# A change to a kernel

A Trainium2 kernel in raw Bass. Each change is traced through the code before it is run; then its result is given, and at the end why.

## The inputs

From the reference program:

~~~python
kernel_name = 'mk_sandwich_d1_jaxref_r4_da72ca'
_drawn_inputs = setup_inputs
def setup_inputs(seed: int=0):
    np.random.seed(seed)
    _w = jnp.asarray
    def _L0_attn_setup():
        import jax, jax.numpy as jnp
        import numpy as np
        DIM = 256
        DIM_HEAD = 64
        HEADS = DIM // DIM_HEAD
        B, N = (2, 512)
        LN_EPS = 1e-05
        RMS_EPS = 1e-08
        def _rmsnorm(x, gamma):
            d = x.shape[-1]
            norm = jnp.linalg.norm(x, axis=-1, keepdims=True) * d ** (-0.5)
            return x / jnp.maximum(norm, RMS_EPS) * gamma
        def _layernorm(x, gamma, beta):
            mu = jnp.mean(x, axis=-1, keepdims=True)
            var = jnp.var(x, axis=-1, keepdims=True)
            return (x - mu) * jax.lax.rsqrt(var + LN_EPS) * gamma + beta
        key = jax.random.key(seed)
        ks = jax.random.split(key, 8)
        s = DIM ** (-0.5)
        return {'x': jax.random.normal(ks[0], (B, N, DIM), dtype=jnp.float32), 'ln_gamma': jnp.ones((DIM,), jnp.float32), 'ln_beta': jnp.zeros((DIM,), jnp.float32), 'q_gamma': jnp.ones((DIM_HEAD,), jnp.float32), 'k_gamma': jnp.ones((DIM_HEAD,), jnp.float32), 'w_q': jax.random.normal(ks[1], (DIM, DIM), jnp.float32) * s, 'w_k': jax.random.normal(ks[2], (DIM, DIM), jnp.float32) * s, 'w_v': jax.random.normal(ks[3], (DIM, DIM), jnp.float32) * s, 'w_o': jax.random.normal(ks[4], (DIM, DIM), jnp.float32) * s, 'b_o': jnp.zeros((DIM,), jnp.float32)}
    _L0_attn_in = _L0_attn_setup()
    def _L0_ffn_setup():
        import jax, jax.numpy as jnp
        import numpy as np
        B, S, H, E = (2, 2048, 256, 8)
        SCALE = 0.5
        key = jax.random.key(seed)
        k1, k2 = jax.random.split(key)
        x = jax.random.normal(k1, (B, S, H), dtype=jnp.float32)
        gate_w = jax.random.normal(k2, (E, H), dtype=jnp.float32) * 0.02
        coeff = SCALE * (1.0 + 0.05 * jnp.arange(E, dtype=jnp.float32))
        expert_w = coeff[:, None, None] * jnp.eye(H, dtype=jnp.float32)
        return {'x': x, 'gate_w': gate_w, 'expert_w': expert_w}
    _L0_ffn_in = _L0_ffn_setup()
    _d = {'L0_attn_x': _L0_attn_in['x'], 'L0_attn_ln_gamma': _L0_attn_in['ln_gamma'], 'L0_attn_ln_beta': _L0_attn_in['ln_beta'], 'L0_attn_q_gamma': _L0_attn_in['q_gamma'], 'L0_attn_k_gamma': _L0_attn_in['k_gamma'], 'L0_attn_w_q': _L0_attn_in['w_q'], 'L0_attn_w_k': _L0_attn_in['w_k'], 'L0_attn_w_v': _L0_attn_in['w_v'], 'L0_attn_w_o': _L0_attn_in['w_o'], 'L0_attn_b_o': _L0_attn_in['b_o'], 'L0_ffn_gate_w': _L0_ffn_in['gate_w'], 'L0_ffn_expert_w': _L0_ffn_in['expert_w']}
    _x0 = _d['L0_attn_x']
    _d['L0_attn_x'] = jax.random.normal(jax.random.fold_in(jax.random.key(seed), 1), (2, 2048, 256), dtype=_x0.dtype)
    del _x0
    return _d
def setup_inputs(seed=0):
    import zlib
    import numpy as np
    out = dict(_drawn_inputs(seed))
    spreads = {'L0_attn_ln_gamma': (1.0, 0.2),
     'L0_attn_ln_beta': (0.0, 0.1),
     'L0_attn_q_gamma': (1.0, 0.2),
     'L0_attn_k_gamma': (1.0, 0.2),
     'L0_attn_b_o': (0.0, 0.1)}
    factors = {}
    for name, (base, spread) in spreads.items():
        noise = np.random.default_rng([zlib.crc32(name.encode()), seed]).standard_normal(out[name].shape)
        drawn = base * np.exp(spread * noise) if base else spread * noise
        out[name] = jnp.asarray(drawn.astype(out[name].dtype))
    for name, factor in factors.items():
        out[name] = (out[name] * factor).astype(out[name].dtype)
    return out
~~~

## The kernel

This version passes the check below. Parts that the changes do not touch are left out, as marked.

~~~python
import math
from contextlib import ExitStack
import concourse.bass as bass
from concourse import mybir
def build(nc, x, wqkvT, woT, weT, wgT, ln_gamma, ln_beta, q_gamma, k_gamma, b_o, out):
    f32, f32r, f16, u32 = mybir.dt.float32, mybir.dt.float32r, mybir.dt.float16, mybir.dt.uint32
    ALU, ACT, AX = mybir.AluOpType, mybir.ActivationFunctionType, mybir.AxisListType
    P = 128
    NB, N, D = x.shape
    DH = q_gamma.shape[0]
    H = D // DH
    KH = D // P
    NE = wgT.shape[1]
    NT = N // P
    TG = 4
    NG = NT // TG
    QB = 1024
    NQB = N // QB
    QT = QB // P
    BANK = 512
    STEPS = NQB * NT
    LAG = 4
    NEF, NEP = 4, 4
# ... lines 24 to 30 stand in the diff
    TOP = 10.5
    nc.disable_value_cache = True
    with ExitStack() as ctx:
        def sb(name, shape, dt):
            return ctx.enter_context(nc.sbuf_tensor(name, shape, dt))
        def sem(name):
            return ctx.enter_context(nc.semaphore(name))
        x_all = sb("x_all", [P, NT, D], f32)
        wqkv_h, wqkv_l = (sb(n, [P, KH, 3 * D], f32r) for n in ("wqkv_h", "wqkv_l"))
        wo_h, wo_l = (sb(n, [P, KH, D], f32r) for n in ("wo_h", "wo_l"))
        we_h, we_l = (sb(n, [P, KH, NE * D], f32r) for n in ("we_h", "we_l"))
        wg_h, wg_l = (sb(n, [P, KH, NE], f32r) for n in ("wg_h", "wg_l"))
# ... lines 43 to 45 left out
        attn = sb("attn", [P, H * NQB * QT, DH], f32)
# ... lines 47 to 50 left out
        y_h, y_l = (sb(n, [P, KH, TG * P], f32r) for n in ("y_h", "y_l"))
        n_h, n_l = (sb(n, [P, KH, TG * P], f32r) for n in ("n_h", "n_l"))
        e_f32 = e_f[:, :, :].rearrange("p s n -> p (s n)")
        y_f = e_f32[:, 0:KH * TG * P].rearrange("p (k n) -> p k n", k=KH)
        sq = [e_f32[:, (2 + i) * 2 * D:(3 + i) * 2 * D] for i in range(2)]
        e_l16 = e_l[:, :, :].rearrange("p s n -> p (s n)")
        qk_n = [e_l16[:, i * 4 * D:(i + 1) * 4 * D].bitcast(f32) for i in range(2)]
        e_h16 = e_h[:, :, :].rearrange("p s n -> p (s n)")
        xhat = e_h16[:, 0:2 * TG * D].bitcast(f32).rearrange("p (t d) -> p t d", d=D)
        qk_s = [a[:, 2048:2048 + 6 * H * DH].rearrange("p (h c) -> p h c", h=2 * H)
                for a in (e_h16, e_l16)]
        q_sq = e_h16[:, 3584:3584 + 2 * D].bitcast(f32)
# ... lines 63 to 71 stand in the diff
        gam, bet = (sb(n, [P, KH], f32) for n in ("gam", "bet"))
        gam_row, bet_row = (e_f32[:, i * D:(i + 1) * D] for i in range(2))
        bo_row = sb("bo_row", [P, D], f32)
        qg_row, kg_row = (sb(n, [P, DH], f32) for n in ("qg_row", "kg_row"))
        gq = sb("gq", [P, DH], f32)
# ... lines 77 to 79 left out
        mv = sb("mv", [P, TG, 2], f32)
        var, sd, rs = (sb(n, [P, TG], f32) for n in ("var", "sd", "rs"))
# ... lines 82 to 87 left out
        nbias = sb("nbias", [P, H], f32)
        rl = sb("rl", [P, H, NT], f32)
        gs = sb("gs", [P, TG, NE], f32)
        gm = sb("gm", [P, TG], f32)
        hot = sb("hot", [P, TG, NE], f32)
# ... lines 93 to 99 stand in the diff
        ps_S = [bank(0, 2), bank(2, 2)]
        ps_O = bank(4, 4).rearrange("p (b c) -> p b c", c=BANK)[:, :, 0:2 * VW].rearrange(
            "p b (q c) -> p b q c", c=VW)
        ps_T = bank(0, 2).rearrange("p (k c) -> p k c", k=KH)
        ps_QK = [bank(2), bank(3)]
        ps_V = [bank(4)[:, 0:D], bank(5)[:, 0:D]]
        ps_TQ = bank(6).bitcast(f16)[:, 0:H * P]
        ps_TK = bank(7).bitcast(f16)[:, 0:2 * H * P]
# ... lines 108 to 114 stand in the diff
        raw_wqkv = raw_q[:, 0:KH * 3 * D].rearrange("p (k n) -> p k n", k=KH)
        raw_wo = raw_q[:, KH * 3 * D:KH * 4 * D].rearrange("p (k n) -> p k n", k=KH)
        raw_wg = sb("raw_wg", [P, KH, NE], f32)
        CQ, CESC, CV, CIV = (c_[:, i:i + 1] for i in range(4))
        tmp = [c_[:, i:i + 1] for i in range(4, 16)]
        owned = {}
        def sems(owner, names, first=2):
            made = [sem("s_" + n) for n in names.split()]
            owned.setdefault(owner, []).extend((m, first) for m in made)
            return made
        def start_of(s):
            return next((first for group in owned.values() for m, first in group if m is s), 0)
        def wait(eng, s, value):
            eng.wait_ge(s, value + start_of(s))
        def start_up(eng, owner):
            for s, first in owned.get(owner, []):
# ... lines 131 to 149 stand in the diff
            ap = ap.unsqueeze(axis)
            shape = list(ap.shape)
            shape[axis] = n
            return ap.to_broadcast(shape)
        def groups(eng, body):
            body(0, first=True)
            with eng.Fori(1, NG - 1) as gi:
                body(gi)
            body(NG - 1, last=True)
        class Chain:
            def __init__(self, eng, s, per):
                self.eng, self.s, self.per = eng, s, per
            def begin(self, g, n=0):
                self.g, self.n = g, n
            def link(self, ins):
                ins.then_inc(self.s, 1)
# ... lines 166 to 174 left out
        def _(sp):
            sp.dma_start(x_all[:, 0:TG, :], x_d[:, 0:TG, :]).then_inc(s_x, 16)
            sp.dma_start(raw_wqkv, wqkvT.rearrange("(k p) n -> p k n", p=P)).then_inc(s_wq, 16)
            sp.dma_start(raw_wo, woT.rearrange("(k p) n -> p k n", p=P)).then_inc(s_wq, 16)
            with sp.Fori(1, NG) as gi:
                wait(sp, s_x, gi * 16)
                sp.dma_start(x_all[:, bass.ds(gi * TG, TG), :], x_d[:, bass.ds(gi * TG, TG), :]).then_inc(s_x, 16)
            def store(b, gi):
                g = b * NG + gi
                wait(sp, s_fin, g + 1)
                sp.dma_start(out_d[:, bass.ds(g * TG, TG), :], x_all[:, bass.ds(gi * TG, TG), :]).then_inc(s_out, 16)
            with sp.Fori(0, NB - 1) as b:
                with sp.Fori(0, NG) as gi:
# ... lines 188 to 191 left out
                    sp.dma_start(x_all[:, bass.ds(gi * TG, TG), :], x_d[:, bass.ds((g + NG) * TG, TG), :]).then_inc(s_x, 16)
# ... lines 193 to 196 left out
        def _(pool):
# ... lines 198 to 201 left out
            for e in range(NE):
                pool.memset(rank[:, e:e + 1], float(NE - e)).then_inc(s_rank, 1)
            for i in range(2 * H):
                pool.memset(rcol[:, i:i + 1], 1.0 if i < H else 1.0 / KSCALE).then_inc(s_rank, 1)
            pool.memset(v_mm[:, :, DH:DH + 1], 1.0).then_inc(s_ones, 1)
# ... lines 207 to 211 left out
            with pool.Fori(0, NB) as b:
                with pool.Fori(0, NG) as gi:
                    for t in range(TG):
# ... lines 215 to 218 left out
                        pool.tensor_tensor(qv, qv, spread(gq[:, :], 1, H), ALU.mult).then_inc(s_qg, 1)
                        wait(pool, s_qg, n + 1)
                        wait(pool, s_qs, n)
                        pool.tensor_tensor(q_sq[:, :], qn, qn, ALU.mult).then_inc(s_q2, 1)
                with pool.Fori(0, H * NQB) as u:
                    unit = b * H * NQB + u
# ... lines 225 to 272 stand in the diff
            start_up(act, "act")
            for col, src in ((gam, ln_gamma), (bet, ln_beta)):
                for k in range(KH):
                    act.dma_start(col[:, k:k + 1], src[k * P:(k + 1) * P].rearrange("(p o) -> p o", o=1)).then_inc(s_small, 16)
            for dst, src in ((gam_row, ln_gamma), (bet_row, ln_beta), (bo_row, b_o), (qg_row, q_gamma), (kg_row, k_gamma)):
                act.dma_start(dst[:, :], src.partition_broadcast(P)).then_inc(s_small, 16)
# ... lines 279 to 281 left out
            act.activation(wqkv_h[:, :, :], raw_wqkv, ACT.Copy).then_inc(s_wh, 1)
            act.activation(wo_h[:, :, :], raw_wo, ACT.Copy).then_inc(s_wh, 1)
            wait(act, s_small, 160)
            act.activation(wg_h[:, :, :], raw_wg[:, :, :], ACT.Copy).then_inc(s_wh, 1)
            act.activation(xhat[:, 0:KH, :], raw_wqkv[:, :, 2 * D:3 * D], ACT.Square, accum_out=part[:, 0:1]).then_inc(s_prepA, 1)
            act.activation(sq[0][:, 0:D], gam_row[:, :], ACT.Square, accum_out=part[:, 1:2]).then_inc(s_prepA, 1)
            act.activation(sq[0][:, D:2 * D], bet_row[:, :], ACT.Square, accum_out=part[:, 2:3]).then_inc(s_prepA, 1)
            wait(act, s_we, 16)
            act.activation(we_h[:, :, :], raw_we, ACT.Copy).then_inc(s_wh, 1)
            wait(act, s_prep, 6)
            act.activation(tmp[7], tmp[6], ACT.Sqrt).then_inc(s_prepA, 1)
            with act.Fori(0, NB) as b:
# ... lines 294 to 296 left out
                def affine(g, dst, done):
                    for k in range(KH):
                        act.activation(dst[:, k, :], ps_T[:, k, :], ACT.Identity, bias=bet[:, k:k + 1],
                                       scale=gam[:, k:k + 1]).then_inc(done, 1)
# ... lines 301 to 326 left out
                def a_act(gi, first=False, last=False):
                    g = b * NG + gi
                    for t in range(TG):
                        n, at = g * TG + t, gi * TG + t
# ... lines 331 to 351 left out
                act.activation(nm[:, 0:H], bank(0)[:, 0:H], ACT.Sqrt).then_inc(s_mx, 1)
                wait(act, s_nb, 2 * b + 2)
                def exp_step(hh, h, k):
                    s = hh * STEPS + k
                    wait(act, s_S, s + 1)
                    if not (isinstance(h, int) and k < NEF):
                        wait(act, s_El, s - NEF + 1)
                    act.activation(e_f[:, k % NEF, :], ps_S[k % 2], ACT.Exp, bias=bias_of(h), scale=CESC).then_inc(s_E, 1)
                    j = k - 1
                    if j in ACT_H:
                        if not (isinstance(h, int) and j < NEP):
                            wait(act, s_PV, s - NEP)
                        wait(act, s_E, s)
                        act.activation(e_h[:, j % NEP, :], e_f[:, j % NEF, :], ACT.Copy).then_inc(s_EhA, 1)
                def bias_of(h):
                    return nbias[:, h:h + 1] if isinstance(h, int) else nbias[:, bass.ds(h, 1)]
                def head_act(b, h):
                    hh = b * H + h
                    for k in range(STEPS):
                        exp_step(hh, h, k)
# ... lines 372 to 409 stand in the diff
            wait(dve, s_prepP, 1)
            wait(dve, s_prepA, 3)
            dve.tensor_scalar(tmp[4], part[:, 1:2], float(D), None, ALU.mult).then_inc(s_prep, 1)
            wait(dve, s_prep, 1)
            dve.tensor_tensor(tmp[5], tmp[4], part[:, 2:3], ALU.add).then_inc(s_prep, 1)
            wait(dve, s_prep, 2)
            dve.tensor_scalar(tmp[8], bank(0)[:, 0:1], 2.0, None, ALU.mult).then_inc(s_prep, 1)
            wait(dve, s_prep, 3)
            dve.tensor_tensor(tmp[9], tmp[5], tmp[8], ALU.mult).then_inc(s_prep, 1)
# ... lines 419 to 421 left out
            dve.tensor_scalar(tmp[6], tmp[10], 2.0 ** -28, None, ALU.mult).then_inc(s_prep, 1)
            wait(dve, s_small, 160)
            dve.tensor_tensor(gq[:, :], qg_row[:, :], kg_row[:, :], ALU.mult).then_inc(s_prep, 1)
            wait(dve, s_prep, 7)
            dve.tensor_reduce(tmp[0], gq[:, :], AX.X, ALU.max, apply_absolute_value=True).then_inc(s_prep, 1)
            wait(dve, s_prep, 8)
            dve.tensor_scalar(tmp[1], tmp[0], 1e-30, 1.0 / QMAX, ALU.max, ALU.mult).then_inc(s_prep, 1)
# ... lines 429 to 439 left out
            dve.tensor_scalar(CESC, tmp[3], 1.0 / (KSCALE * math.sqrt(DH)), None, ALU.mult).then_inc(s_prep, 1)
            wait(dve, s_prep, 16)
            dve.tensor_scalar(gq[:, :], gq[:, :], CQ, None, ALU.mult).then_inc(s_const, 1)
            for i, (w, hi, lo) in enumerate(((raw_wqkv, wqkv_h, wqkv_l), (raw_wo, wo_h, wo_l), (raw_wg[:, :, :], wg_h, wg_l), (raw_we, we_h, we_l))):
                wait(dve, s_wh, i + 1)
                dve.tensor_tensor(lo[:, :, :], w, hi[:, :, :].bitcast(f32), ALU.subtract).then_inc(s_ws, 1)
            ln_a = Chain(dve, s_dve, 2 * TG + 1)
            qk_a = Chain(dve, s_dq, 2)
            with dve.Fori(0, NB) as b:
# ... lines 449 to 504 left out
                def a_dve(gi, first=False, last=False):
                    g = b * NG + gi
                    for t in range(TG):
                        n, at = g * TG + t, gi * TG + t
# ... lines 509 to 536 left out
                dve.tensor_scalar(nbias[:, :], nm[:, 0:H], CESC, None, ALU.mult).then_inc(s_nb, 1)
                wait(dve, s_nb, 2 * b + 1)
                dve.tensor_scalar(nbias[:, :], nbias[:, :], -KSCALE * math.sqrt(DH), TOP, ALU.mult, ALU.add).then_inc(s_nb, 1)
                def parts(hh, h, k):
                    s = hh * STEPS + k
                    if not (isinstance(h, int) and k < NEP):
                        wait(dve, s_PV, s - NEP + 1)
                    if k in ACT_H:
                        wait(dve, s_EhA, hh * len(ACT_H) + act_h(k) + 1)
                    else:
                        wait(dve, s_E, s + 1)
                        dve.tensor_copy(e_h[:, k % NEP, :], e_f[:, k % NEF, :]).then_inc(s_EhD, 1)
                        wait(dve, s_EhD, hh * (STEPS - len(ACT_H)) + k - act_h(k) + 1)
                    dve.tensor_tensor(e_l[:, k % NEP, :], e_f[:, k % NEF, :], e_h[:, k % NEP, :], ALU.subtract).then_inc(s_El, 1)
                def move_out(unit):
                    wait(dve, s_PV, unit * NT + NT)
                    wait(dve, s_sum, unit)
# ... lines 554 to 566 left out
                wait(dve, s_sum, b * H * NQB + H * NQB)
                dve.reciprocal(rl[:, :, :], lsum[:, :].rearrange("p (h t) -> p h t", h=H)).then_inc(s_rl, 1)
                wait(dve, s_rl, 2 * b + 1)
                dve.tensor_scalar(rl[:, :, :], rl[:, :, :], CIV, None, ALU.mult).then_inc(s_rl, 1)
                front = Chain(dve, s_c, 2 * (2 * TG + 1))
# ... lines 572 to 583 stand in the diff
                    front.follow()
                    dve.sem_inc(s_held, 1)
                    for t in range(TG):
                        front.link(dve.bn_aggr(mv[:, t, :], st[:, t, :]))
                    front.follow()
                    dve.tensor_scalar(var[:, :], mv[:, :, 1], LN_EPS, None, ALU.add).then_inc(s_var3, 1)
                def projected(g):
                    front.begin(g)
                    wait(dve, s_xa, g)
                    for i in range(2):
                        wait(dve, s_Y, 2 * g + i + 1)
                        dve.tensor_tensor(y[:, 2 * i:2 * i + 2, :], ps_Y[i].rearrange("p (t d) -> p t d", d=D),
                                          spread(bo_row[:, :], 1, 2), ALU.add).then_inc(s_yb, 1)
                    wait(dve, s_yb, 2 * g + 2)
                    variances(lambda t: y[:, t, :])
                def normal_y(g):
                    wait(dve, s_sd3, 2 * g + 1)
                    front.link(dve.reciprocal(rs[:, :], sd[:, :]))
                    front.follow()
                    for t in range(TG):
                        dve.tensor_scalar(y[:, t, :], y[:, t, :], mv[:, t, 0:1], rs[:, t:t + 1], ALU.subtract,
                                          ALU.mult).then_inc(s_yn, 1)
                def second_stats(g, gi):
                    wait(dve, s_xa, g + 1)
                    wait(dve, s_yn, g * TG + TG)
                    variances(lambda t: x_tile(gi, t))
                def normal_x(g, gi):
# ... lines 611 to 632 stand in the diff
                    own.follow()
                    own.link(dve.tensor_tensor(hot[:, :, :], gs[:, :, :], bc(gm[:, :]), ALU.is_equal))
                    own.follow()
                    own.link(dve.tensor_tensor(hot[:, :, :], hot[:, :, :], rk, ALU.mult))
                    own.follow()
                    own.link(dve.tensor_reduce(gm[:, :], hot[:, :, :], AX.X, ALU.max))
                    own.follow()
# ... lines 640 to 663 stand in the diff
                        last5.begin(g)
                    last5.link(dve.bn_stats(st5[:, t, :], xe_tile(gi, t)))
                def sum_variances(g):
                    last5.follow()
                    dve.sem_inc(s_held, 1)
                    for t in range(TG):
# ... lines 670 to 722 stand in the diff
            def split_mm(dst, terms, start=True):
                n = len(terms)
                for i, (l, r) in enumerate(terms):
                    ins = pe.matmul(dst, l, r, start=(i == 0), stop=(i == n - 1))
                return ins
            wait(pe, s_ones, 1)
            wait(pe, s_prepA, 1)
            pe.matmul(bank(0)[:, 0:1], ones[:, :], part[:, 0:1], start=True, stop=True).then_inc(s_prepP, 1)
# ... lines 731 to 733 left out
            def transpose_group(g, done):
                for k in range(KH):
                    for t in range(TG):
                        ins = pe.transpose(ps_T[:, k, t * P:(t + 1) * P], xhat[:, t, k * P:(k + 1) * P], ident[:, :])
                ins.then_inc(done, 1)
            def three(t, w_h, w_l, c0, c1, a_h=y_h, a_l=y_l):
                tok = slice(t * P, (t + 1) * P)
                return [(a[:, k, tok], w[:, k, c0:c1]) for a, w in ((a_h, w_h), (a_l, w_h), (a_h, w_l)) for k in range(KH)]
            def project(n, t):
# ... lines 743 to 745 left out
                split_mm(ps_V[t % 2], three(t % TG, wqkv_h, wqkv_l, 2 * D, 3 * D)).then_inc(s_P, 1)
            def transpose_qk(n, t):
# ... lines 748 to 753 left out
                for h in range(H):
                    for a in range(2):
                        ins = pe.transpose(ps_TK[:, (2 * h + a) * P:(2 * h + a + 1) * P],
                                           qs[:, H + h, a * DH:(a + 2) * DH], ident16[:, :])
                ins.then_inc(s_T2, 1)
            with pe.Fori(0, NB) as b:
# ... lines 760 to 788 left out
                def scores(hh, h, k):
                    s = hh * STEPS + k
                    qb, j = k // NT, k % NT
                    first = isinstance(h, int)
# ... lines 793 to 795 left out
                    for a in range(2):
# ... lines 797 to 800 left out
                        for c in range(QB // BANK):
                            at = qb * QB + c * BANK
                            qt = q_T[:, h * N + at:h * N + at + BANK] if first else q_T[:, bass.ds(h * N + at, BANK)]
                            ins = pe.matmul(ps_S[k % 2][:, c * BANK:(c + 1) * BANK], kt, qt, start=(a == 0), stop=(a == 1),
                                            skip_group_check=True)
                    nc.disable_value_cache = True
                    ins.then_inc(s_S, 1)
                def pv(hh, h, k, unit):
# ... lines 809 to 811 left out
                    at = j * H + h
# ... lines 813 to 815 left out
                    for q in range(QT):
                        if j == 0 and q % (QT // 2) == 0:
                            wait(pe, s_Oev, 2 * unit - 1 + q // (QT // 2))
                        for e, w in ((e_h, VW), (e_l, DH + 1)):
                            ins = pe.matmul(ps_O[:, q // 2, q % 2, 0:w], e[:, k % NEP, q * P:(q + 1) * P], v(w),
# ... lines 821 to 823 left out
                    ins.then_inc(s_PV, 1)
# ... lines 825 to 834 left out
                with pe.Fori(1, H) as h:
                    head_pe(b, h)
                for k in range(STEPS - LAG, STEPS):
                    pv(b * H + H - 1, H - 1, k, b * H * NQB + H * NQB - 1)
                wait(pe, s_ws, 4)
                def attention_T(g):
                    wait(pe, s_at, g + 1)
# ... lines 842 to 893 stand in the diff
    from concourse.bass_utils import run_bass_kernel_spmd
    def get(name):
        return np.asarray(inputs[name])
    we = get("L0_ffn_expert_w")
# ... lines 898 to 916 left out
~~~

## The check

Each version is built for the chip and then run in the instruction-level simulator with its race detector on. The run must end, and the outputs must be finite and agree with the reference within bounds. A version can fail by a data race, a semaphore race, a deadlock, NaN or inf, wrong values, a read of memory that it has not written, or a refusal by the build. The simulator fills memory that was never written with NaN and refuses most reads of bytes that still belong to an earlier tile.

## Change 1, to the kernel above

~~~diff
--- before.py
+++ after.py
@@ -24,7 +24,10 @@
     VW = DH + 1 + DH
     VS = VW + 1
     XR = 4
-    NX = NE
+    BY_ACT = (1, 3)
+    BY_DVE = [e for e in range(NE) if e not in BY_ACT]
+    NX, NA = len(BY_DVE), len(BY_ACT)
+    GATE = 6
     LN_EPS, RMS_EPS = 1e-5, 1e-8
     KSCALE = 32.0
     QMAX = 512.0
@@ -63,9 +66,11 @@
         k32 = k_T[:, :, :].rearrange("p a n -> p (a n)").bitcast(f32)
         q32 = q_T[:, :].bitcast(f32)
         xa = q32[:, 0:TG * D].rearrange("p (t d) -> p t d", d=D)
-        xn = q32[:, TG * D:2 * TG * D].rearrange("p (t d) -> p t d", d=D)
+        g_T = q32[0:NE, TG * D:TG * (D + P)]
         xe = k32[:, 0:NT * D].rearrange("p (t d) -> p t d", d=D)
-        f_b = k32[:, NT * D:(NT + 2) * D].rearrange("p (i d) -> p i d", d=D)
+        f_b, f_c = (k32[:, (NT + i) * D:(NT + i + 2) * D].rearrange("p (i d) -> p i d", d=D)
+                    for i in (0, 2))
+        halves = ((y_h, y_l), (n_h, n_l))
         ident = sb("ident", [P, P], f32)
         ident16 = sb("ident16", [P, P], f16)
         ones = sb("ones", [P, P], f32)
@@ -93,7 +98,7 @@
         rank = sb("rank", [P, NE], f32)
         st5 = sb("st5", [P, TG, 6], f32)
         mv5 = sb("mv5", [P, TG, 2], f32)
-        var5, sd5, rs5 = (sb(n, [P, TG], f32) for n in ("var5", "sd5", "rs5"))
+        var5, sd5, rs5, nb5 = (sb(n, [P, TG], f32) for n in ("var5", "sd5", "rs5", "nb5"))
         banks = ctx.enter_context(nc.psum_tensor("banks", [P, 8 * BANK], f32))
         def bank(i, n=1):
             return banks[:, i * BANK:(i + n) * BANK]
@@ -108,7 +113,8 @@
         ps_X = [bank(2 + i) for i in range(XR)]
         ps_Y = [bank(6), bank(7)]
         ps_T3 = bank(6, 2).rearrange("p (k c) -> p k c", k=KH)
-        ps_G = bank(0)[:, 0:TG * NE]
+        ps_GT = bank(0)[0:NE, :]
+        ps_G = bank(1)[:, 0:TG * NE]
         raw_we = k_T[:, :, :].rearrange("p a n -> p (a n)").bitcast(f32)[:, 0:KH * NE * D].rearrange(
             "p (k n) -> p k n", k=KH)
         raw_q = q_T[:, :].bitcast(f32)
@@ -131,19 +137,19 @@
                 eng.sem_inc(s, first)
         s_x, s_small, s_wq, s_we, s_out = (sem("s_" + n) for n in "x small wq we out".split())
         s_id, s_rank, s_ones, s_qg, s_q2 = sems("pool", "id rank ones qg q2")
-        s_att, s_sum, s_at, s_xa, s_fs, s_fin = sems("pool", "att sum at xa fs fin")
+        s_att, s_sum, s_at, s_xa, s_fa, s_fs, s_fin = sems("pool", "att sum at xa fa fs fin")
         s_prep, s_const, s_ws = sems("dve", "prep const ws")
         s_dve, s_dq, s_var, s_xh, s_ys, s_ss, s_qkn, s_lo, s_vl, s_qe, s_qs, s_mxD, s_nb = sems(
             "dve", "dve dq var xh ys ss qkn lo vl qe qs mxD nb")
         s_held, = sems("dve", "held")
         s_EhD, s_El, s_Oev = sems("dve", "EhD El Oev")
-        s_c, s_rl, s_al, s_yb, s_var3, s_yn, s_xn, s_nl, s_Gr, s_c5, s_var5, s_f5 = sems(
-            "dve", "c rl al yb var3 yn xn nl Gr c5 var5 f5")
+        s_c, s_rl, s_al, s_yb, s_var3, s_yn, s_xn, s_nl, s_Gr, s_c5, s_var5, s_nb5 = sems(
+            "dve", "c rl al yb var3 yn xn nl Gr c5 var5 nb5")
         s_Xr, = sems("dve", "Xr", NX + 1)
         s_prepA, s_wh, s_sd, s_y, s_yh, s_sq, s_vh, s_nr, s_hi, s_ke, s_mx = sems("act", "prepA wh sd y yh sq vh nr hi ke mx")
-        s_E, s_EhA, s_ah, s_sd3, s_nh, s_sd5, s_xc = sems("act", "E EhA ah sd3 nh sd5 xc")
+        s_E, s_EhA, s_ah, s_sd3, s_nh, s_sd5, s_f5, s_XA, s_gT = sems("act", "E EhA ah sd3 nh sd5 f5 XA gT")
         s_prepP, s_T, s_P, s_T2, s_mxT, s_mxB = sems("pe", "prepP T P T2 mxT mxB")
-        s_S, s_PV, s_T3, s_Y, s_T4, s_G, s_X = sems("pe", "S PV T3 Y T4 G X")
+        s_S, s_PV, s_T3, s_Y, s_T4, s_GT, s_G, s_X = sems("pe", "S PV T3 Y T4 GT G X")
         x_d = x.rearrange("b (t p) d -> p (b t) d", p=P)
         out_d = out.rearrange("b (t p) d -> p (b t) d", p=P)
         def spread(ap, axis, n):
@@ -225,48 +231,47 @@
                     wait(pool, s_Oev, 2 * unit + 2)
                     pool.tensor_tensor(attn[:, bass.ds(u * QT, QT), :], ov[:, :, 0:DH], ov[:, :, DH + 1:], ALU.add).then_inc(s_att, 1)
                     pool.tensor_copy(lsum[:, bass.ds(u * QT, QT)], ov[:, :, DH]).then_inc(s_sum, 1)
+                def tiles(gi, n=TG, t=0):
+                    return slice(gi * TG + t, gi * TG + t + n)
                 def normalise(gi):
-                    tiles = bass.ds(gi * TG, TG)
                     wait(pool, s_T3, b * NG + gi)
                     pool.tensor_tensor(xa.rearrange("p t (h d) -> p h t d", h=H),
-                                       attn[:, :, :].rearrange("p (h t) d -> p h t d", h=H)[:, :, tiles, :],
-                                       spread(rl[:, :, tiles], 3, DH), ALU.mult).then_inc(s_at, 1)
+                                       attn[:, :, :].rearrange("p (h t) d -> p h t d", h=H)[:, :, tiles(gi), :],
+                                       spread(rl[:, :, tiles(gi)], 3, DH), ALU.mult).then_inc(s_at, 1)
                 def residual(gi):
                     g = b * NG + gi
                     y = y_f[:, :, :].rearrange("p k (t d) -> p (k t) d", d=D)
                     wait(pool, s_yn, g * TG + TG)
-                    xg = x_all[:, bass.ds(gi * TG, TG), :]
-                    pool.tensor_tensor(xg, xg, y, ALU.add).then_inc(s_xa, 1)
+                    pool.tensor_tensor(x_all[:, tiles(gi), :], x_all[:, tiles(gi), :], y, ALU.add).then_inc(s_xa, 1)
                 def expert_sum(gi, t):
                     n = (b * NG + gi) * TG + t
-                    xt = xe[:, bass.ds(gi * TG + t, 1), :].rearrange("p o d -> p (o d)")
-                    wait(pool, s_Xr, n * NE + NE)
-                    pool.tensor_tensor(xt, xt, f_b[:, t % 2, :], ALU.add).then_inc(s_fs, 1)
+                    xt = xe[:, gi * TG + t, :]
+                    wait(pool, s_Xr, n * NX + NX)
+                    wait(pool, s_T4, b * NG + gi + 1)
+                    pool.tensor_tensor(xt, xt, f_b[:, t % 2, :], ALU.add).then_inc(s_fa, 1)
+                    wait(pool, s_fa, n + 1)
+                    pool.tensor_tensor(xt, xt, f_c[:, t % 2, :], ALU.add).then_inc(s_fs, 1)
                 def finish(gi):
                     g = b * NG + gi
                     wait(pool, s_f5, g * TG + TG)
-                    xg = x_all[:, bass.ds(gi * TG, TG), :]
-                    pool.tensor_tensor(xg, xg, xe[:, bass.ds(gi * TG, TG), :], ALU.add).then_inc(s_fin, 1)
-                def c_pool(gi, first=False, last=False, more=True):
-                    for t in range(TG):
-                        expert_sum(gi, t)
-                        if t == 1 and not last:
-                            residual(gi + 1)
-                        if t == 1 and not first:
-                            finish(gi - 1)
-                        if t == 1 and more:
-                            normalise(gi + 2)
+                    pool.tensor_tensor(x_all[:, tiles(gi), :], x_all[:, tiles(gi), :], xe[:, tiles(gi), :], ALU.add).then_inc(s_fin, 1)
                 wait(pool, s_rl, 2 * b + 2)
                 wait(pool, s_att, b * H * NQB + H * NQB)
                 wait(pool, s_S, (b * H + H) * STEPS)
                 normalise(0)
                 normalise(1)
                 residual(0)
-                c_pool(0, first=True)
-                with pool.Fori(1, NG - 2) as gi:
-                    c_pool(gi)
-                c_pool(NG - 2, more=False)
-                c_pool(NG - 1, last=True, more=False)
+                for gi in range(NG):
+                    if gi + 2 < NG:
+                        normalise(gi + 2)
+                    for t in range(2):
+                        expert_sum(gi, t)
+                    if gi + 1 < NG:
+                        residual(gi + 1)
+                    if gi:
+                        finish(gi - 1)
+                    for t in range(2, TG):
+                        expert_sum(gi, t)
                 finish(NG - 1)
         @block.scalar
         def _(act):
@@ -372,38 +377,65 @@
                 head_act(b, 0)
                 with act.Fori(1, H) as h:
                     head_act(b, h)
-                def front_act(g):
+                def high_attention(g, gi):
                     wait(act, s_T3, g + 1)
-                    wait(act, s_Y, 2 * g)
-                    act.activation(y_h[:, :, :], ps_T3, ACT.Copy).then_inc(s_ah, 1)
+                    if gi >= 2:
+                        wait(act, s_X, (g - 1) * TG * XR)
+                    act.activation(halves[gi % 2][0][:, :, :], ps_T3, ACT.Copy).then_inc(s_ah, 1)
                 def root3(g, i):
                     wait(act, s_var3, 2 * g + i + 1)
                     act.activation(sd[:, :], var[:, :], ACT.Sqrt).then_inc(s_sd3, 1)
                 def high_n(g, gi):
-                    wait(act, s_xn, g * TG + TG)
-                    act.activation(xe[:, bass.ds(gi * TG, TG), :], xn, ACT.Copy).then_inc(s_xc, 1)
                     wait(act, s_T4, g + 1)
-                    wait(act, s_X, g * TG * XR)
-                    act.activation(n_h[:, :, :], ps_T, ACT.Copy).then_inc(s_nh, 1)
+                    wait(act, s_Y, 2 * g + 2)
+                    act.activation(halves[gi % 2][0][:, :, :], ps_T, ACT.Copy).then_inc(s_nh, 1)
+                def move_gate(g):
+                    wait(act, s_GT, g + 1)
+                    wait(act, s_G, g)
+                    act.activation(g_T, ps_GT, ACT.Copy).then_inc(s_gT, 1)
+                def weigh(g, t):
+                    n = g * TG + t
+                    if t == 0:
+                        wait(act, s_Gr, (g + 1) * GATE)
+                    wait(act, s_fs, n - 1)
+                    for e, f in zip(BY_ACT, (f_c, f_b)):
+                        wait(act, s_X, n * XR + e // 2 + 1)
+                        act.activation(f[:, t % 2, :], ps_X[e // 2][:, (e % 2) * D:(e % 2) * D + D], ACT.Copy,
+                                       scale=hot[:, t, e:e + 1]).then_inc(s_XA, 1)
                 def root5(g):
                     wait(act, s_var5, g + 1)
                     act.activation(sd5[:, :], var5[:, :], ACT.Sqrt).then_inc(s_sd5, 1)
-                def c_act(gi, first=False, last=False):
-                    g = b * NG + gi
-                    if not last:
-                        front_act(g + 1)
-                    if not first:
+                def normal_sums(g, gi):
+                    wait(act, s_nb5, g + 1)
+                    for t in range(TG):
+                        xt = xe[:, gi * TG + t, :]
+                        act.activation(xt, xt, ACT.Identity, bias=nb5[:, t:t + 1], scale=rs5[:, t:t + 1]).then_inc(s_f5, 1)
+                g0 = b * NG
+                high_attention(g0, 0)
+                root3(g0, 0)
+                root3(g0, 1)
+                high_n(g0, 0)
+                for gi in range(NG):
+                    g, more = g0 + gi, gi + 1 < NG
+                    if more:
+                        high_attention(g + 1, gi + 1)
+                    move_gate(g)
+                    weigh(g, 0)
+                    if gi:
                         root5(g - 1)
-                    if not last:
+                    weigh(g, 1)
+                    if more:
                         root3(g + 1, 0)
+                    if gi:
+                        normal_sums(g - 1, gi - 1)
+                    weigh(g, 2)
+                    if more:
                         root3(g + 1, 1)
+                    weigh(g, 3)
+                    if more:
                         high_n(g + 1, gi + 1)
-                front_act(b * NG)
-                root3(b * NG, 0)
-                root3(b * NG, 1)
-                high_n(b * NG, 0)
-                groups(act, c_act)
-                root5(b * NG + NG - 1)
+                root5(g0 + NG - 1)
+                normal_sums(g0 + NG - 1, NG - 1)
         @block.vector
         def _(dve):
             start_up(dve, "dve")
@@ -572,12 +604,13 @@
                 last5 = Chain(dve, s_c5, 2 * TG + 1)
                 y = y_f[:, :, :].rearrange("p k (t d) -> p (k t) d", d=D)
                 def x_tile(gi, t):
-                    return x_all[:, bass.ds(gi * TG + t, 1), :].rearrange("p o d -> p (o d)")
+                    return x_all[:, gi * TG + t, :]
                 def xe_tile(gi, t):
-                    return xe[:, bass.ds(gi * TG + t, 1), :].rearrange("p o d -> p (o d)")
-                def low_attention(g):
+                    return xe[:, gi * TG + t, :]
+                def low_attention(g, gi):
                     wait(dve, s_ah, g + 1)
-                    dve.tensor_tensor(y_l[:, :, :], ps_T3, y_h[:, :, :].bitcast(f32), ALU.subtract).then_inc(s_al, 1)
+                    hi, lo = halves[gi % 2]
+                    dve.tensor_tensor(lo[:, :, :], ps_T3, hi[:, :, :].bitcast(f32), ALU.subtract).then_inc(s_al, 1)
                 def variances(src):
                     for t in range(TG):
                         front.link(dve.bn_stats(st[:, t, :], src(t)))
@@ -611,22 +644,21 @@
                     wait(dve, s_sd3, 2 * g + 2)
                     front.link(dve.reciprocal(rs[:, :], sd[:, :]))
                     front.follow()
-                    wait(dve, s_T4, g)
-                    wait(dve, s_xc, g)
-                    for t in range(TG):
-                        dve.tensor_scalar(xn[:, t, :], x_tile(gi, t), mv[:, t, 0:1], rs[:, t:t + 1], ALU.subtract,
+                    for t in range(TG):
+                        dve.tensor_scalar(xe_tile(gi, t), x_tile(gi, t), mv[:, t, 0:1], rs[:, t:t + 1], ALU.subtract,
                                           ALU.mult).then_inc(s_xn, 1)
-                def low_n(g):
+                def low_n(g, gi):
                     wait(dve, s_nh, g + 1)
-                    dve.tensor_tensor(n_l[:, :, :], ps_T, n_h[:, :, :].bitcast(f32), ALU.subtract).then_inc(s_nl, 1)
-                GATE = 6
+                    hi, lo = halves[gi % 2]
+                    dve.tensor_tensor(lo[:, :, :], ps_T, hi[:, :, :].bitcast(f32), ALU.subtract).then_inc(s_nl, 1)
                 def choose(g):
                     own = Chain(dve, s_Gr, GATE)
                     own.begin(g)
                     bc = lambda a: spread(a, 2, NE)
                     rk = spread(rank[:, :], 1, TG)
                     wait(dve, s_G, g + 1)
-                    wait(dve, s_Xr, g * TG * NE)
+                    wait(dve, s_Xr, g * TG * NX)
+                    wait(dve, s_XA, g * TG * NA)
                     own.link(dve.tensor_copy(gs[:, :, :], ps_G.rearrange("p (t e) -> p t e", e=NE)))
                     own.follow()
                     own.link(dve.tensor_reduce(gm[:, :], gs[:, :, :], AX.X, ALU.max))
@@ -640,24 +672,20 @@
                     own.link(dve.tensor_tensor(hot[:, :, :], rk, bc(gm[:, :]), ALU.is_equal))
                     own.follow()
                     assert own.n == GATE
-                def select(g, gi, t):
-                    m = (g * TG + t) * NE
-                    if t == 0:
-                        wait(dve, s_xc, g + 1)
-                    for e in range(NE):
-                        if e % 2 == 0:
-                            wait(dve, s_X, (g * TG + t) * XR + e // 2 + 1)
-                        if e >= 2:
-                            wait(dve, s_Xr, m + e - 1)
-                        src, w = ps_X[e // 2][:, (e % 2) * D:(e % 2) * D + D], hot[:, t, e:e + 1]
-                        fb = f_b[:, t % 2, :]
-                        if e == 1:
-                            wait(dve, s_fs, g * TG + t - 1)
-                            dve.tensor_scalar(fb, src, w, None, ALU.mult).then_inc(s_Xr, 1)
-                        else:
-                            a = xe_tile(gi, t) if e % 2 == 0 else fb
-                            dve.scalar_tensor_tensor(out=a, in0=src, scalar=w, in1=a, op0=ALU.mult,
-                                                     op1=ALU.add).then_inc(s_Xr, 1)
+                def select(g, gi, t, experts=BY_DVE):
+                    n = g * TG + t
+                    for e in experts:
+                        i = BY_DVE.index(e)
+                        wait(dve, s_X, n * XR + e // 2 + 1)
+                        if e == 0 and t == 0:
+                            wait(dve, s_T4, g + 1)
+                        if e - 2 in BY_DVE:
+                            wait(dve, s_Xr, n * NX + BY_DVE.index(e - 2) + 1)
+                        elif e:
+                            wait(dve, s_XA, n * NA + BY_ACT.index(e - 2) + 1)
+                        a = xe_tile(gi, t) if e % 2 == 0 else f_b[:, t % 2, :]
+                        dve.scalar_tensor_tensor(out=a, in0=ps_X[e // 2][:, (e % 2) * D:(e % 2) * D + D],
+                                                 scalar=hot[:, t, e:e + 1], in1=a, op0=ALU.mult, op1=ALU.add).then_inc(s_Xr, 1)
                 def sum_stats(g, gi, t):
                     wait(dve, s_fs, g * TG + t + 1)
                     if t == 0:
@@ -670,53 +698,54 @@
                         last5.link(dve.bn_aggr(mv5[:, t, :], st5[:, t, :]))
                     last5.follow()
                     dve.tensor_scalar(var5[:, :], mv5[:, :, 1], LN_EPS, None, ALU.add).then_inc(s_var5, 1)
-                def normal_sum(g, gi):
+                def sum_factors(g):
                     wait(dve, s_sd5, g + 1)
+                    last5.begin(g, 2 * TG)
+                    wait(dve, s_f5, g * TG)
                     last5.link(dve.reciprocal(rs5[:, :], sd5[:, :]))
                     last5.follow()
-                    for t in range(TG):
-                        dve.tensor_scalar(xe_tile(gi, t), xe_tile(gi, t), mv5[:, t, 0:1], rs5[:, t:t + 1], ALU.subtract,
-                                          ALU.mult).then_inc(s_f5, 1)
-                def c_dve(gi, first=False, last=False):
-                    g = b * NG + gi
-                    if not last:
-                        low_attention(g + 1)
-                    choose(g)
-                    select(g, gi, 0)
-                    if not first:
-                        last5.begin(g - 1)
-                        last5.n = TG - 1
-                        sum_stats(g - 1, gi - 1, TG - 1)
-                        sum_variances(g - 1)
-                    if not last:
-                        projected(g + 1)
-                    select(g, gi, 1)
-                    if not first:
-                        normal_sum(g - 1, gi - 1)
-                    if not last:
-                        normal_y(g + 1)
-                    sum_stats(g, gi, 0)
-                    select(g, gi, 2)
-                    if not last:
-                        second_stats(g + 1, gi + 1)
-                    sum_stats(g, gi, 1)
-                    if not last:
-                        normal_x(g + 1, gi + 1)
-                    select(g, gi, 3)
-                    sum_stats(g, gi, 2)
-                    if not last:
-                        low_n(g + 1)
+                    dve.scalar_tensor_tensor(out=nb5[:, :], in0=mv5[:, :, 0], scalar=-1.0, in1=rs5[:, :], op0=ALU.mult,
+                                             op1=ALU.mult).then_inc(s_nb5, 1)
                 g0 = b * NG
-                low_attention(g0)
+                low_attention(g0, 0)
                 projected(g0)
                 normal_y(g0)
                 second_stats(g0, 0)
                 normal_x(g0, 0)
-                low_n(g0)
-                groups(dve, c_dve)
+                low_n(g0, 0)
+                for gi in range(NG):
+                    g, more = g0 + gi, gi + 1 < NG
+                    if more:
+                        low_attention(g + 1, gi + 1)
+                    choose(g)
+                    select(g, gi, 0)
+                    if gi:
+                        last5.begin(g - 1, TG - 1)
+                        sum_stats(g - 1, gi - 1, TG - 1)
+                        sum_variances(g - 1)
+                    if more:
+                        projected(g + 1)
+                    select(g, gi, 1)
+                    if gi:
+                        sum_factors(g - 1)
+                    if more:
+                        normal_y(g + 1)
+                    sum_stats(g, gi, 0)
+                    select(g, gi, 2)
+                    if more:
+                        second_stats(g + 1, gi + 1)
+                    sum_stats(g, gi, 1)
+                    if more:
+                        normal_x(g + 1, gi + 1)
+                    select(g, gi, 3, BY_DVE[:4])
+                    if more:
+                        low_n(g + 1, gi + 1)
+                    select(g, gi, 3, BY_DVE[4:])
+                    sum_stats(g, gi, 2)
+                last5.begin(g0 + NG - 1, TG - 1)
                 sum_stats(g0 + NG - 1, NG - 1, TG - 1)
                 sum_variances(g0 + NG - 1)
-                normal_sum(g0 + NG - 1, NG - 1)
+                sum_factors(g0 + NG - 1)
         @block.tensor
         def _(pe):
             start_up(pe, "pe")
@@ -842,52 +871,65 @@
                     wait(pe, s_yb, 2 * g)
                     for k in range(KH):
                         for t in range(TG):
-                            ins = pe.transpose(ps_T3[:, k, t * P:(t + 1) * P],
-                                               xa[:, t, k * P:(k + 1) * P], ident[:, :])
+                            ins = pe.transpose(ps_T3[:, k, t * P:(t + 1) * P], xa[:, t, k * P:(k + 1) * P], ident[:, :])
                     ins.then_inc(s_T3, 1)
-                def project_attention(g):
+                def project_attention(g, gi):
                     wait(pe, s_al, g + 1)
                     for i in range(2):
                         for t in range(2 * i, 2 * i + 2):
-                            ins = split_mm(ps_Y[i][:, (t % 2) * D:(t % 2 + 1) * D], three(t, wo_h, wo_l, 0, D))
+                            ins = split_mm(ps_Y[i][:, (t % 2) * D:(t % 2 + 1) * D],
+                                           three(t, wo_h, wo_l, 0, D, *halves[gi % 2]))
                         ins.then_inc(s_Y, 1)
-                def norm_T(g):
+                def norm_T(g, gi):
                     wait(pe, s_xn, g * TG + TG)
-                    wait(pe, s_Gr, g * 6)
+                    wait(pe, s_Gr, g * GATE)
                     for k in range(KH):
                         for t in range(TG):
-                            ins = pe.transpose(ps_T[:, k, t * P:(t + 1) * P],
-                                               xn[:, t, k * P:(k + 1) * P], ident[:, :])
+                            ins = pe.transpose(ps_T[:, k, t * P:(t + 1) * P], xe[:, gi * TG + t, k * P:(k + 1) * P], ident[:, :])
                     ins.then_inc(s_T4, 1)
-                def gate(g):
+                def gate(g, gi):
+                    hi, lo = halves[gi % 2]
                     wait(pe, s_nl, g + 1)
-                    for t in range(TG):
-                        ins = split_mm(ps_G[:, t * NE:(t + 1) * NE], three(t, wg_h, wg_l, 0, NE, n_h, n_l))
+                    split_mm(ps_GT, [(w[:, k, :], a[:, k, :]) for a, w in ((hi, wg_h), (lo, wg_h), (hi, wg_l))
+                                     for k in range(KH)]).then_inc(s_GT, 1)
+                def gate_T(g):
+                    wait(pe, s_gT, g + 1)
+                    for t in range(TG):
+                        ins = pe.matmul(ps_G[:, t * NE:(t + 1) * NE], g_T[:, t * P:(t + 1) * P], ident[0:NE, 0:NE],
+                                        start=True, stop=True)
                     ins.then_inc(s_G, 1)
-                def experts(g, t):
-                    for c in range(XR):
-                        wait(pe, s_Xr, (g * TG + t) * NE - NE + 2 * c + 2)
-                        split_mm(ps_X[c], three(t, we_h, we_l, c * BANK, (c + 1) * BANK, n_h, n_l)).then_inc(s_X, 1)
-                def c_pe(gi, last=False):
-                    g = b * NG + gi
-                    if not last:
-                        attention_T(g + 1)
-                    gate(g)
-                    experts(g, 0)
-                    if not last:
-                        project_attention(g + 1)
-                    for t in range(1, TG):
-                        experts(g, t)
-                    if not last:
-                        norm_T(g + 1)
+                def experts(g, gi, t, chunks):
+                    n = g * TG + t
+                    for c in chunks:
+                        pair = (2 * c, 2 * c + 1)
+                        wait(pe, s_Xr, (n - 1) * NX + 1 + max(BY_DVE.index(e) for e in pair if e in BY_DVE))
+                        for e in pair:
+                            if e in BY_ACT:
+                                wait(pe, s_XA, (n - 1) * NA + 1 + BY_ACT.index(e))
+                        split_mm(ps_X[c], three(t, we_h, we_l, c * BANK, (c + 1) * BANK, *halves[gi % 2])).then_inc(s_X, 1)
                 wait(pe, s_E, (b * H + H) * STEPS)
                 wait(pe, s_Oev, 2 * (b * H * NQB + H * NQB))
-                attention_T(b * NG)
-                project_attention(b * NG)
-                norm_T(b * NG)
-                with pe.Fori(0, NG - 1) as gi:
-                    c_pe(gi)
-                c_pe(NG - 1, last=True)
+                g0 = b * NG
+                attention_T(g0)
+                project_attention(g0, 0)
+                attention_T(g0 + 1)
+                norm_T(g0, 0)
+                for gi in range(NG):
+                    g, more = g0 + gi, gi + 1 < NG
+                    gate(g, gi)
+                    experts(g, gi, 0, range(1))
+                    gate_T(g)
+                    experts(g, gi, 0, range(1, XR))
+                    if more:
+                        project_attention(g + 1, gi + 1)
+                    for t in (1, 2):
+                        experts(g, gi, t, range(XR))
+                    experts(g, gi, 3, range(2))
+                    if more:
+                        norm_T(g + 1, gi + 1)
+                    experts(g, gi, 3, range(2, XR))
+                    if gi + 2 < NG:
+                        attention_T(g + 2)
 def kernel(**inputs):
     import numpy as np
     import concourse.bacc as bacc
~~~

### Trace

1. Hunks in order.
 - Constants: BY_ACT=(1,3), BY_DVE=[0,2,4,5,6,7], NX=6, NA=2, GATE=6.
 - Buffers: xn goes; g_T is [8,512] f32 inside q_T; f_c is added in k_T; halves pairs y_h/y_l with n_h/n_l.
 - nb5 is added; ps_GT is in bank 0 and ps_G moves to bank 1.
 - Semaphores: s_fa, s_nb5, s_XA, s_gT, s_GT are added, s_f5 moves to ACT, s_xc goes.
 - Pool, ACT, DVE and PE phase C is unrolled over gi=0..3 inside the b loop. ACT takes experts 1 and 3 and the last normalisation. The gate is computed transposed, moved, then turned back.

2. Space. With N=2048, D=256: xe covers f32 columns 0..4095 of k_T, f_b 4096..4607, f_c 4608..5119. Phase A forms 2·H·P key columns per tile in ps_TK, which suggests 8·2048 fp16 = 8192 f32 columns; the declaration is left out. Old f_b already went past 4096. g_T is columns 1024..1535 of q32, inside the old xn range. New SBUF is only nb5, 16 bytes a partition.

3. Halves. Does a group overwrite halves still in use? high_attention(g) writes halves[gi%2]; PE reads them in project_attention(g). high_n(g) reuses the same pair, waiting `s_Y, 2 * g + 2`, which is both projections of g. PE had waited s_al, so the low-part read is done too. low_n waits s_nh g+1 and follows. For gi=2, `wait(act, s_X, (g - 1) * TG * XR)` with g=2 gives 16, all of group 0's experts; the gate precedes them on PE. gi=3 gives 32, all of group 1's. For gi=0,1 the s_T3 wait comes from PE after its earlier reads; the Trainium skill says matmuls complete in program order. Closed.

4. Banks 0 and 1. norm_T(g) writes both, after `s_Gr, g * GATE` (choose(g-1) has read ps_G). high_n then low_n read them; gate(g) waits s_nl g+1 before writing bank 0. move_gate waits s_GT g+1, and s_G g frees g_T. gate_T waits s_gT g+1 and writes bank 1; choose waits s_G g+1. In group 0, start offsets make s_G>=0 hold. norm_T(g+1) needs Gr (g+1)*6, which implies G and gT. Closed.

5. Gate operands. ps_GT[8,512] takes stationary w[:,k,:] [128,8] and moving a[:,k,:] [128,512], both f32r: 512 output columns, one bank. The product pairs are the earlier hi·hi, lo·hi, hi·lo. gate_T takes g_T[8,128] and ident[0:8,0:8], both f32, giving [128,8] at columns t*8. Each start/stop is a complete group, so the bit clearing by the next group loses no sum. Values are the transposed logits unchanged. ACT may read PSUM and write eight partitions of SBUF.

6. Banks 6 and 7. attention_T(g+1) is issued before group g's experts. Its wait s_yb 2(g+1) means projected(g) has read both Y banks. project_attention(g+1) waits s_al g+2, which follows ACT's read. xa has one slot: normalise(gi) waits s_T3 b*NG+gi, so its previous contents are transposed. Closed.

7. Expert counts. For tile n, experts chunk 0 waits Xr (n-1)*6+1 and XA (n-1)*2+1; chunk 1 Xr +2, XA +2; chunk 2 Xr +4; chunk 3 Xr +6. At n=0 these are -5,-4,-2,0 plus the start 7, and XA -1,0 plus 2: nonnegative and met. At n=5 chunk 0 waits Xr 25 and XA 9, tile 4's expert 0 and expert 1. At n=31 chunk 3 waits 186, all of tile 30's reads. Both readers of each shared bank are covered before PE rewrites it.

8. Accumulation order. ACT writes expert 1 into f_c and expert 3 into f_b. DVE e=5 waits XA n*2+2 before updating f_b; e=7 waits for e=5. Even experts start from xe, already normal_x's result, in order 0,2,4,6. Does Pool read f_c unsynchronised, having no s_XA wait? Its `s_Xr, n * NX + NX` includes e=5, which waited both ACT writes. The second add waits s_fa n+1. Slot reuse: ACT waits s_fs n-1, so tile n-2 is finished. All eight contributions and the residual x are present.

9. xe in place. normal_x writes group gi's tiles; norm_T reads them; select e=0,t=0 waits s_T4 g+1 before updating, and later tiles inherit that. Pool waits Xr and T4. sum_stats waits s_fs. sum_factors waits `s_f5, g * TG` before rewriting rs5/nb5, so group g-1's ACT reads are over. nb5=-mean·rs5 and Identity(rs5·x+nb5) is the old formula. finish waits s_f5 g*4+4. Closed.

10. Chain counts: begin(g-1,3), one stats link, four aggregations give 8; the factors reopen at 8 and the reciprocal makes 9, the declared 2·TG+1. sum_stats(g,0) begins g only afterwards. Chain's method bodies are partly left out.

11. Is there a cycle? Middle trip g=1. DVE's low_attention(2) needs ACT's high_attention(2), which needs attention_T(2) and X 16, both from the PE's trip 0. choose needs gate_T, which needs move_gate. select 0 needs weigh 0. sum_variances(0) frees root5(0), then weigh 1. projected(2) frees root3 before normal_y; select 1 lets Pool add tile 1 and, after normal_y, do residual(2). sum_factors(0) precedes ACT normal_sums(0), then weigh 2. second_stats frees root3(…,1), then weigh 3 and normal_x's sd.

12. The tail: `select(g, gi, 3, BY_DVE[:4])` includes e=4,5, chunk 2, which PE issues after norm_T(g+1). That needs only normal_x, earlier on DVE, and Gr. high_n comes after weigh 3 (chunks 0,1) and T4, so low_n proceeds, then chunk 3. At gi=3 the `more` branches drop on all engines; Pool finishes group 2 then 3. No cycle.

13. Batch 2: waits carry g=4..7 with cumulative counts. PE's phase-A transposes follow its g_T reads. The k_T writer's guard is left out; Pool reads f_c before the final finish, and that finish is the last xe access as before.

14. Same-bank reads: DVE e=0 and ACT e=1 both wait s_X n*4+1 and read different halves of bank 2; e=2 and e=3 do so on bank 3. Nothing orders them. The Trainium skill's PSUM page says even ScalarE-read with VectorE-read on one bank and quadrant collides on silicon. No bytes are written by either, so as a memory race this is read against read; a detector that models bank collisions would object. This stays open as a real risk.

15. ACT operands: Copy with a per-partition scale and zero bias is within the `func(scale * in + bias)` form; the skill says Copy has operand handling of its own without forbidding it.

16. Weighing: ordering, counts and arithmetic close. The riskiest new access is Pool's f_c read, closed by e=5's XA wait within s_Xr. The concurrent bank reads are the main remaining danger. The forecast is a pass, with a bank conflict the likeliest alternative.

Verdict before the run: it passes the check (chance of passing: 73 in 100).

### Result

The version failed with a data race.

~~~text
PsumBankConflict: PSUM bank conflict (core 0): DVE READ(banks) and the earlier Activation READ(banks) both use PSUM bank 2, partitions 0-31, and nothing orders them: the earlier instruction is Activation instruction #335 and engine DVE is only synchronized with Activation instructions through #334.
Prior Instruction I-3637 : ACT Activation wait:S[s_X]>=R[Activation_tmp_3634] out=[dt.float32@k_T_set+4608:[[8192, 128], [1, 256]]] in=[dt.float32@banks_set+1280:[[4096, 128], [1, 256]], 0, dt.float32@hot_set+1:[[32, 128], [1, 1]], 0] func=ActivationFunctionType.Copy  update:S[s_XA]++1
Current Instruction I-8072 : DVE TensorScalarPtr wait:S[s_T4]>=R[DVE_tmp_8069] out=[dt.float32@k_T_set:[[8192, 128], [1, 256]]] in=[dt.float32@banks_set+1024:[[4096, 128], [1, 256]], dt.float32@hot_set:[[32, 128], [1, 1]], dt.float32@k_T_set:[[8192, 128], [1, 256]]] op0=AluOpType.mult reverse0=False op1=AluOpType.add reverse1=False apply_transpose=False is_tensor_scalar_addr=False is_scalar_tensor_tensor=True is_tensor_tensor_scan=False negate_second_output=False  update:S[s_Xr]++1
~~~

## Trying a fix

Step 14 found this fault: DVE I-8072 is expert 0 in `select`, and Activation I-3637, #335, is expert 1 in `weigh`, both reading bank 2. Experts 2 and 3 share bank 3 likewise. A repair can order each pair; `s_XA` waits in `select` do.

~~~diff
--- before.py
+++ after.py
@@ -678,4 +678,6 @@
                         i = BY_DVE.index(e)
                         wait(dve, s_X, n * XR + e // 2 + 1)
+                        if e + 1 in BY_ACT:
+                            wait(dve, s_XA, n * NA + BY_ACT.index(e + 1) + 1)
                         if e == 0 and t == 0:
                             wait(dve, s_T4, g + 1)
~~~

Expert 0 now follows ACT's read of bank 2 and expert 2 its read of bank 3; PE already waits for both readers before rewriting either. Expert 5 waited for count n*NA+2 in the same `select` call, and neither ACT read needs this tile's DVE work, so the earlier waits add no cycle. Later `s_XA` increments follow the counted ones on ACT. A hidden second fault, likely at a left-out batch boundary, is the remaining risk. Chance of passing: 82 in 100.

The patched version passed the check.

The run confirms that the check passes once experts 0 and 2 wait; the patched version was not run on a chip. The patch cures the fault. It rules out an overlap of DVE's read with ACT's within bank 2 and within bank 3, and makes expert 5's `s_XA` wait redundant. "neither ACT read needs this tile's DVE work" is false: both read `hot`, which `choose` writes earlier on DVE. They need nothing from this tile's `select`.

## Why change 1 failed

The rule is the Trainium skill's PSUM page: two engines may not access one bank and quadrant at once, reads included. On trn2 it measured ScalarE-read with VectorE-read raising the error, with mostly wrong data for the colliding readers, so a run on a chip in which these reads overlap can give wrong results. The earlier kernel read all eight experts on DVE, so no two engines read the experts' results from one bank.

The trace in hindsight. Step 14 found the exact pair and wrote "Nothing orders them", then left it open as "read against read". The forecast of a pass gave more weight to a check that counts only conflicts over bytes, although the step itself said that a detector of bank collisions would object. The printed failure list does not name bank conflicts, but the PSUM page cited in that same step includes reads against reads. That page, with `ps_X[e // 2]` and the equal `s_X` waits, showed before the run that the code breaks the chip's rule; that the check reports it, the run showed.

Step 16 is false where it says "ordering, counts and arithmetic close", since step 14 was left open. A fault that step 14 showed to be unordered should have ranked first, with a failure by bank conflict as the forecast.

The recounted numbers of step 7 hold: -5, -4, -2, 0 plus 7 for `s_Xr`, 25 and 9 at n=5, and 186 at n=31. The 8192 columns in step 2 agree with the message's partition step. Step 14's second pair, experts 2 and 3, was never reported by a run; the patched version orders it with the first.

To carry over. When work on PSUM results is split between ScalarE and VectorE, list the bank and quadrant of each engine's reads as well as writes. An unordered pair of accesses by two different engines to one bank and quadrant is a fault even at disjoint columns.
